# A change to a kernel

A Trainium2 kernel in raw Bass. Each change is traced through the code before it is run; then its result is given, and at the end why.

## The inputs

From the reference program:

~~~python
kernel_name = 'mk_flamingo_gated_d2_seqx_r8_b286d2'
~~~

The reference program's inputs, by name, type and shape:

~~~text
x: float32 [4, 256, 128]
ctx_512: float32 [4, 512, 64]
g_xattn: float32 [2]
g_ffn: float32 [2]
L0_xattn_Wk: float32 [128, 128]
L0_xattn_bk: float32 [128]
L0_xattn_Wq: float32 [128, 128]
L0_xattn_bq: float32 [128]
L0_xattn_Wv: float32 [128, 128]
L0_xattn_bv: float32 [128]
L0_xattn_Wck: float32 [64, 128]
L0_xattn_bck: float32 [128]
L0_xattn_Wcq: float32 [128, 128]
L0_xattn_bcq: float32 [128]
L0_xattn_Wcv: float32 [64, 128]
L0_xattn_bcv: float32 [128]
L0_xattn_Wp: float32 [128, 128]
L0_xattn_bp: float32 [128]
L0_ffn_gate_w: float32 [8, 128]
L0_ffn_wi_gate: float32 [8, 512, 128]
L0_ffn_wi_up: float32 [8, 512, 128]
L0_ffn_wo: float32 [8, 128, 512]
L1_xattn_Wq: float32 [128, 128]
L1_xattn_bq: float32 [128]
L1_xattn_Wk: float32 [64, 128]
L1_xattn_bk: float32 [128]
L1_xattn_Wv: float32 [64, 128]
L1_xattn_bv: float32 [128]
L1_ffn_Wg: float32 [8, 128]
L1_ffn_bg: float32 [8]
L1_ffn_w1: float32 [8, 256, 128]
L1_ffn_w2: float32 [8, 128, 128]
~~~

## The kernel

This version passes the check below. Parts that the changes do not touch are left out, as marked.

~~~python
import math
from contextlib import ExitStack
import concourse.bass as bass
from concourse import mybir
F32 = mybir.dt.float32
BF16 = mybir.dt.bfloat16
U32 = mybir.dt.uint32
ALU = mybir.AluOpType
ACT = mybir.ActivationFunctionType
AX = mybir.AxisListType
P = 128
BANK = 512
# ... lines 13 to 18 left out
def flamingo_gated_kernel(nc, a, out):
    B, S, D = a["x"].shape
    SC, DC = a["ctx_512"].shape[1:]
# ... lines 22 to 24 left out
    NT = B * S // P
# ... lines 26 to 29 left out
    E = a["L0_ffn_gate_w"].shape[0]
# ... lines 31 to 39 left out
    KW = S + SC
# ... lines 41 to 48 left out
    with ctx:
        def sb(name, shape, dt=F32):
            return ctx.enter_context(nc.sbuf_tensor(name, shape, dt))
        def sem(name):
            return ctx.enter_context(nc.semaphore(name))
        x_sb = sb("x_sb", [P, NT, D])
# ... lines 55 to 75 left out
        tanh_g = sb("tanh_g", [P, 4])
        gw_rows = sb("gw_rows", [E, 2, D])
        gw_t = sb("gw_t", [P, 2, E])
        ident = sb("ident", [P, P])
# ... lines 80 to 83 left out
        ones_b = sb("ones_b", [P, KW], BF16)
# ... lines 85 to 103 left out
        N_P_PARTS = P_BATCHES * 3 * XW // (2 * BANK)
        N_P_MORE = NPT - 2 * (2 * XW // BANK) - N_P_PARTS
        p_more = sb("p_more", [P, N_P_MORE * BANK])
        p_slots = [x.rearrange("p (s n) -> p s n", n=BANK)[:, i, :]
                   for x, m in ((qk[:, :, :].rearrange("p s n -> p (s n)"), 2 * XW // BANK),
                                (qk_r[:, :, :].rearrange("p s n -> p (s n)"), 2 * XW // BANK),
                                (p_more[:, :], N_P_MORE),
                                (parts[:, 0:P_BATCHES].rearrange("p b c n -> p (b c n)")[:, 0:N_P_PARTS * 2 * BANK]
                                 .bitcast(F32), N_P_PARTS)) for i in range(m)]
        ot_sb = sb("ot_sb", [P, BANK])
# ... lines 114 to 121 left out
        x1_sb = sb("x1_sb", [P, NT, D])
        c_sb = x1_sb[:, :, :].rearrange("p t (u d) -> p (t u) d", d=DC)
# ... lines 124 to 129 left out
        w_top = sb("w_top", [P, 2, NT])
# ... lines 131 to 169 left out
        hh1 = q_place(0, 2 * BANK).rearrange("p (s k) -> p s k", s=2)
# ... lines 171 to 173 left out
        got = sb("got", [P, 2, NT, D])
        bv_wide = got[:, 0, 0, :]
        k1_t = q_place(AFTER_HH + 6 * D, NC * P)
        sg = qk_r[:, :, SC:SC + BANK]
        acc = k_place(3, 0, NT * D).rearrange("p (t d) -> p t d", t=NT)
        v1 = q_place(AFTER_HH + 6 * D + NC * P, NC * D).rearrange("p (t d) -> p t d", t=NC)
        q1_t = qk[:, :, SC:SC + BANK]
        def q1_of(first, end):
            return q1_t[:, first // (BANK // P), first % (BANK // P) * P:first % (BANK // P) * P + (end - first) * P]
        raw1 = raw1_f.rearrange("p (e m d) -> p e m d", e=E, m=3)
        w1_t = k_place(0, 0, E * 3 * P).rearrange("p (e m f) -> p e m f", e=E, m=3)
        p1 = qk[:, :, 0:SC]
        p1_t = qk_r[:, :, 0:SC]
# ... lines 187 to 192 stand in the diff
        in_x = [sem(f"in_x{i}") for i in range(2)]
        in_ctx = [sem(f"in_ctx{i}") for i in range(2)]
        in_wck = sem("in_wck")
        in_wq = sem("in_wq")
        in_w = sem("in_w")
        wide_in = sem("wide_in")
        in_late = sem("in_late")
# ... lines 200 to 204 left out
        stats_in = [sem(f"stats_in{i}") for i in range(4)]
        rstd_in = [sem(f"rstd_in{i}") for i in range(4)]
        h_in = [sem(f"h_in{i}") for i in range(4)]
# ... lines 208 to 235 left out
        x1_in = sem("x1_in")
# ... lines 237 to 252 left out
        got_in = [[sem(f"got_in{s}{k}") for k in range(2)] for s in range(3)]
# ... lines 254 to 257 left out
        wt_in = [sem(f"wt_in{i}") for i in range(2)]
# ... lines 259 to 262 left out
        dn_taken = [sem(f"dn_taken{i}") for i in range(2)]
        kv1_full = sem("kv1_full")
        kv1_act = sem("kv1_act")
        q1_full = sem("q1_full")
        q1_act = sem("q1_act")
        sc1_full = sem("sc1_full")
        nm1_in = sem("nm1_in")
        p1_in = sem("p1_in")
        p1t_full = sem("p1t_full")
# ... lines 272 to 277 stand in the diff
        def linker(eng, s):
            count = [0]
            def link(ins):
                count[0] += 1
                ins.then_inc(s, 1)
                eng.wait_ge(s, count[0])
            return link
# ... lines 285 to 319 left out
        turn_at = {u[1]: i for i, u in enumerate(pass1) if u[0] == "turn"}
        turn_at[NPART - 1] = len(pass1)
        split_after = {b: max(i for i, u in enumerate(pass1) if u[0] != "turn" and u[1] == b)
# ... lines 323 to 331 left out
        NHT = TOK // BANK
        TPH = BANK // P
        EARLY = 3 * QT
        EARLY_AT = dict(rows=81, project=83, turn=89, router=91, count=94)
        BACK = ((0, 2), (2, 4), (4, 8))
        ROWS_AT, QUERIES_AT = 1, 2
        def groups_of(i):
            return {0: ((0, 2), (2, 4), (4, 8)), 1: ((0, EARLY), (EARLY, 8)), 2: BACK}.get(i, ((0, 4), (4, 8)))
        def expert_weights(e):
# ... lines 341 to 346 stand in the diff
        N_ZERO = 2
        FAR = 1.0e6
        N_CONSTS = 14
        DOWN_AFTER = 1
        KV1_BANK = [2, 3, 4, 5] * 2
        N_IN_LATE = 10
        N_IN_WCK, N_IN_WQ, N_IN_W = 2, 6, 7
        UNITS1 = [(s, e) for s in range(NHT) for e in range(E)]
        CHOOSE_AFTER, WEIGH_AFTER = 2, 3
        HALF_AFTER, ROUTER_AFTER = 1, 2
        DN_BANK = [6, 7, 1, 0]
        W_BANK = [2, 4, 5, 6]
# ... lines 359 to 365 stand in the diff
        def gate_up_bank(i, m):
            return bank(GU_BANK[i % 3] + m)[:, 0:SLOTS]
        def down_bank(e, t):
            return bank(LAST_DOWN[t] if e == E - 1 else 6)
        WEIGH_AT = 16
        def taken_after(i):
            return 0 if i < WEIGH_AFTER else min(i, 2 * (i - WEIGH_AFTER) + 1)
# ... lines 373 to 375 left out
        PIECE, TPP = BANK // LAST_PIECES, TPH // LAST_PIECES
# ... lines 377 to 416 left out
        def _(sp):
            x_in, c_in = a["x"].rearrange("b (t p) d -> p (b t) d", p=P), a["ctx_512"].rearrange("b (t p) d -> p (b t) d", p=P)
            sp.dma_start(x_sb[:, 0:QT, :], x_in[:, 0:QT, :]).then_inc(in_x[0], 16)
# ... lines 420 to 422 left out
            sp.dma_start(x_sb[:, QT:NT, :], x_in[:, QT:NT, :]).then_inc(in_x[1], 16)
            sp.dma_start(c_sb[:, CT:NC, :], c_in[:, CT:NC, :]).then_inc(in_ctx[1], 16)
            def pad(b):
                for r in (M_ROW, M_ROW + 1):
                    sp.dma_start(every(kcat, b, r), ones_b[:, :]).then_inc(pad_in[b], 16)
# ... lines 428 to 448 left out
            def load_late():
# ... lines 450 to 454 left out
                load(b1_row[:, :], a["L1_xattn_bq"].unsqueeze(0))
                for w, n in ((w1_k, "k"), (w1_v, "v")):
                    load(w[0:DC, :], a["L1_xattn_W" + n])
                    load(w[DC:DC + 1, :], a["L1_xattn_b" + n].unsqueeze(0))
                assert count[0] == N_IN_LATE, count[0]
            def load_experts(b):
                if b < 3:
                    sp.wait_ge(s2_full, 3 * H * (b + 1))
                for e in (2 * b, 2 * b + 1):
                    for m, w in enumerate(expert_weights(e)):
# ... lines 465 to 469 left out
            for n in range(NPART):
# ... lines 471 to 486 left out
                if n in (3, 4):
                    for rows, w in zero_rows[n - 3:n - 2]:
                        n_each = rows.shape[0] * rows.shape[1] // P // w
                        sp.dma_start(rows.rearrange("r d -> (r d)").rearrange("(p m w) -> p m w", p=P, w=w),
                                     zeros[:, 0:w].unsqueeze(1).to_broadcast([P, n_each, w])).then_inc(zeroed, 16)
# ... lines 492 to 510 left out
            for s, (first, end) in enumerate(BACK):
                for k in range(2):
                    sp.dma_start(got[:, k, first:end, :], back[k, :, first:end, :]).then_inc(got_in[s][k], 16)
            out_v = out.rearrange("b (t p) d -> p (b t) d", p=P)
            done_tiles = [(0, TPH)] + [(TPH + c * TPP, TPH + (c + 1) * TPP) for c in range(LAST_PIECES)]
            for n, (first, end) in enumerate(done_tiles):
                sp.wait_ge(dn_taken[1], E if n == 0 else LAST_UNIT + n)
                sp.dma_start(out_v[:, first:end, :], x_sb[:, first:end, :]).then_inc(stored, 16)
            sp.wait_ge(stored, 16 * len(done_tiles))
        @block.gpsimd
        def _(pool):
# ... lines 522 to 529 left out
            link(pool.memset(ident[:, :], 0.0))
            const(pool.affine_select(out=ident[:, :], in_=ident[:, :], pattern=[[-1, P]], compare_op=ALU.not_equal,
# ... lines 532 to 534 left out
            pool.memset(ones_b[:, :], 1.0).then_inc(zero_in, 1)
            def rstd_group(i, first, end):
                tiles = slice(first, end)
                pool.wait_ge(stats_in[i], end)
# ... lines 539 to 549 left out
            const(pool.tensor_copy(ident_b[:, :], ident[:, :]))
# ... lines 551 to 554 left out
            const(pool.affine_select(out=upto_b[:, :], in_=ones_b[:, 0:P], pattern=[[1, P]], compare_op=ALU.is_ge,
# ... lines 556 to 564 left out
            link(pool.tensor_scalar(rank_off[:, :], rank_off[:, :], CAPACITY - 0.5, float(TOK), ALU.is_ge, ALU.mult))
            const(pool.tensor_scalar(rank_off[:, :], rank_off[:, :], -1.0, None, ALU.add))
# ... lines 567 to 579 left out
            def normalise(n):
                pool.wait_ge(rec_in, n + 1)
                link(pool.tensor_tensor(o_n[:, n % 2].rearrange("p k h d -> p (k h) d"),
                                        o_sb[:, n % 2].rearrange("p k h d -> p (k h) d")[:, :, 0:HD],
                                        o_rec[:, n % 2].rearrange("p k h -> p (k h)").unsqueeze(2)
                                        .to_broadcast([P, 2 * QT * QUAD, HD]), ALU.mult))
                b, at = n // (H // QUAD), n % (H // QUAD) * QUAD * HD
                pool.tensor_tensor(y_sb[:, QT * b:QT * (b + 1), at:at + QUAD * HD],
                                   o_n[:, n % 2, 0:QT].rearrange("p t h d -> p t (h d)"),
                                   o_n[:, n % 2, QT:2 * QT].rearrange("p t h d -> p t (h d)"),
                                   ALU.add).then_inc(y_in, 1)
            def add_bias():
                pool.wait_ge(in_late, 16 * N_IN_LATE)
                pool.wait_ge(tanh_in, 1)
                link(pool.tensor_tensor(b_p[:, :], b_p[:, :], bp_v[:, :], ALU.add))
                link(pool.tensor_scalar(bp_g[:, :], b_p[:, :], tanh_g[:, 0:1], None, ALU.mult))
                pool.tensor_tensor(x1_sb[:, :, :], x_sb[:, :, :], bp_g[:, :].unsqueeze(1).to_broadcast([P, NT, D]),
                                   ALU.add).then_inc(xb_in, 1)
# ... lines 598 to 606 left out
            for n in range(SPLIT_POOL, NPART - 1):
                head = next(x for x in range(0, NHEAD, 2) if pass1_before(3 * x // 2) > split_after[n])
                split_before.setdefault(head, []).append(n)
            for head in range(NHEAD):
# ... lines 611 to 618 left out
                if head % QUAD == 1 and 3 * QUAD <= head < (TAIL + 3) * QUAD:
                    normalise(head // QUAD - 3)
# ... lines 621 to 627 left out
            pool.wait_ge(zeroed, 16 * N_ZERO)
            pool.wait_ge(put_in, 1)
            for i in range(2 * EARLY):
                if i == RSTD_PUT:
                    rstd_group(1, *groups_of(1)[1])
                put(i // 2, i % 2)
            pool.wait_ge(put_in, 2)
# ... lines 635 to 640 stand in the diff
                for t in range(NST):
                    if e == E - 1 and t > 0:
                        pool.wait_ge(dn_taken[0], E + t)
                    m = ST_ROWS[t]
                    pool.indirect_dma_start(out=rows_back[:, :],
                                            out_offset=bass.IndirectOffsetOnAxis(ap=back_at[0:m, e, t:t + 1], axis=0),
                                            in_=eo[0:m, e % 2, t, :], in_offset=None, bounds_check=last_back,
# ... lines 648 to 653 left out
        def _(act):
# ... lines 655 to 660 left out
            act.dma_start(w_ck[DC:DC + 1, :], a["L0_xattn_bck"].unsqueeze(0)).then_inc(in_wck, 16)
            for c, name in ((B_Q, "bq"), (B_CQ, "bcq"), (B_K, "bk")):
                act.dma_start(b_rows[c:c + 1, :], a["L0_xattn_" + name].unsqueeze(0)).then_inc(in_wq, 16)
            act.wait_ge(consts, 2)
            act.activation(table[:, :], half_neg[:, 0:1], ACT.Exp)
            def split_middle(b):
                act.wait_ge(rest_in, b + 1)
                act.activation(parts[:, b, 1, :], qk_r[:, b % 2, :], ACT.Copy).then_inc(mid_in, 1)
            for j, (kind, i) in enumerate(jobs):
                if j == job_at("k", 0) + 1:
                    load(w_v[:, :], a["L0_xattn_Wv"])
                    load(bv_col[:, :], a["L0_xattn_bv"].unsqueeze(1))
                    load(w_cv[0:DC, :], a["L0_xattn_Wcv"])
                    load(w_cv[DC:DC + 1, :], a["L0_xattn_bcv"].unsqueeze(0))
# ... lines 675 to 690 left out
                if kind == "ct":
                    act.activation(c_t[0:DC, i * BANK:(i + 1) * BANK], src[0:DC, :], ACT.Copy).then_inc(job_act, 1)
                elif kind == "xt":
                    act.activation(h_t[:, i * S:(i + 1) * S], src[:, 0:S], ACT.Copy).then_inc(job_act, 1)
                elif kind == "bias":
                    act.activation(b_col[:, :], src[:, 0:3], ACT.Copy).then_inc(job_act, 1)
# ... lines 697 to 704 left out
                elif kind == "bv":
                    act.activation(bp_v[:, :], src[:, 0:D], ACT.Copy).then_inc(job_act, 1)
                elif kind == "v":
                    act.activation(v_aug[:, QT * i:QT * (i + 1), :, 0:HD],
                                   src[:, 0:QT * D].rearrange("p (t h d) -> p t h d", t=QT, h=H),
                                   ACT.Copy).then_inc(job_act, 1)
                elif kind == "cv":
                    act.activation(v_aug[:, NT + CT * i:NT + CT * (i + 1), :, 0:HD],
                                   src.rearrange("p (t h d) -> p t h d", t=CT, h=H), ACT.Copy).then_inc(job_act, 1)
                else:
                    act.activation(dst[:, QW + S:XW], src[:, :], ACT.Copy).then_inc(job_act, 1)
                    if i >= SPLIT_DVE:
                        act.wait_ge(job_act, taken_count(j))
                        act.activation(parts[:, i, 0, :], dst, ACT.Copy).then_inc(high_act, 1)
            act.wait_ge(in_w, 16 * N_IN_W)
            act.activation(tanh_g[:, :], gates[:, :], ACT.Tanh).then_inc(tanh_in, 1)
            def take_values(n):
# ... lines 722 to 724 left out
                act.activation(ot_sb[:, :], bank(O_BANK), ACT.Copy).then_inc(ot_in, 1)
            act.wait_ge(parts_in, B)
            parts_under = {}
            for i in range(N_P_PARTS):
                for n in range(i * 2 * BANK // (3 * XW), ((i + 1) * 2 * BANK - 1) // (3 * XW) + 1):
                    if n not in parts_under.values():
                        parts_under[NPT - N_P_PARTS + i] = n
            def take_sums(n):
# ... lines 733 to 735 left out
                act.activation(o_sb[:, n % 2], s2_bank(ot_place[n]).rearrange("p (k h c) -> p k h c", k=2 * QT, h=QUAD)
                               [:, :, :, 0:HA], ACT.Copy).then_inc(p_in, 1)
            for u in range(3 * NHEAD):
                head, w = 2 * (u // 6) + u % 2, (S + P if u % 6 < 2 else BANK)
# ... lines 740 to 751 left out
            def take_ht(i):
                act.wait_ge(ht_full[i], 1)
                act.activation(h_t[:, 0:BANK], bank(0), ACT.Copy).then_inc(ht_act[i], 1)
# ... lines 755 to 757 left out
            def take_weights(e, j):
# ... lines 759 to 762 left out
                act.activation(w_t[e][:, j, :], bank(W_BANK[k % N_W]), ACT.Copy).then_inc(wt_in[0], 1)
            def routed_experts():
                def take_down(e):
# ... lines 766 to 768 left out
                    act.activation(eo[:, e % 2, 0:2], bank(6)[:, 0:2 * D].rearrange("p (t d) -> p t d", t=2), ACT.Copy)
                    for side in range(2):
                        ins = act.activation(eo[0:HALF, e % 2, 2, side * HALF:(side + 1) * HALF],
                                             bank(6)[side * HALF:(side + 1) * HALF, 2 * D:2 * D + HALF], ACT.Copy)
                    ins.then_inc(dn_taken[0], 1)
# ... lines 774 to 778 left out
                def take_last_down(t):
# ... lines 780 to 782 left out
                    if t < NST - 1:
                        ins = act.activation(eo[:, (E - 1) % 2, t], down_bank(E - 1, t)[:, t * D:(t + 1) * D], ACT.Copy)
                    else:
                        for side in range(2):
                            ins = act.activation(eo[0:HALF, (E - 1) % 2, 2, side * HALF:(side + 1) * HALF],
                                                 down_bank(E - 1, 2)[side * HALF:(side + 1) * HALF, 2 * D:2 * D + HALF],
                                                 ACT.Copy)
                    ins.then_inc(dn_taken[0], 1)
# ... lines 791 to 822 left out
            for j in range(2 * B):
                act.wait_ge(kv1_full, j + 1)
                src = bank(KV1_BANK[j])
                if j < B:
                    act.activation(k1_t[:, j * BANK:(j + 1) * BANK], src, ACT.Copy).then_inc(kv1_act, 1)
                else:
                    dst = v1[:, CT * (j - B):CT * (j - B + 1), :]
                    act.activation(dst, src.rearrange("p (t d) -> p t d", t=CT), ACT.Copy).then_inc(kv1_act, 1)
            routed_experts()
            act.activation(table[:, :], half_neg[:, 0:1], ACT.Exp)
            def take_weights1(e):
                act.wait_ge(tr_full[1], e + 1)
                act.activation(w1_t[:, e], bank(W1_BANK[e])[:, 0:3 * P].rearrange("p (m f) -> p m f", m=3),
                               ACT.Copy).then_inc(wt_in[1], 1)
            def take_rows(s):
                first, end = BACK[s]
                act.wait_ge(ht_full[2], s + 1)
                act.activation(h_t[:, first * P:end * P], bank(HT_BANK)[:, 0:(end - first) * P],
                               ACT.Copy).then_inc(ht_act[2], 1)
            def take_queries(s):
                first, end = BACK[s]
                act.wait_ge(q1_full, s + 1)
                act.activation(q1_of(first, end), bank(Q1_BANK)[:, 0:(end - first) * P], ACT.Identity,
                               bias=b1_col[:, :]).then_inc(q1_act, 1)
            def exp1(t):
                act.wait_ge(nm1_in, t + 1)
                if t >= 2:
                    act.wait_ge(p1t_full, t - 1)
                act.activation(p1[:, t % 2, :], bank(t % 2), ACT.Exp, bias=s1_nmax[:, t:t + 1],
                               accum_out=s1_sum[:, t:t + 1]).then_inc(p1_in, 1)
            def take_turned1(t):
                act.wait_ge(p1t_full, t + 1)
# ... lines 855 to 867 stand in the diff
                take_turned1(t)
                if t == ROWS_AT:
                    take_rows(2)
                if t == QUERIES_AT:
                    take_queries(2)
            dense_experts()
        @block.vector
        def _(dve):
            link = linker(dve, dve_step)
            def permute(dst, src):
                dve.tensor_copy(dst.rearrange("k (par d pair) -> k par d pair", pair=PAIR, par=PAR),
                                src[:, :].rearrange("k (pair par d) -> k par d pair", pair=PAIR, par=PAR))\
                   .then_inc(perm_in, 1)
            def halves(s):
                return range(s * TPH, (s + 1) * TPH)
            def padded_variance(i, first, end):
                dve.tensor_scalar(ln_rstd[:, first:end], ln_mv[:, first:end, 1], EPS, None,
                                  ALU.add).then_inc(stats_in[i], end - first)
            def statistics(i, s, x):
                tiles = range(*groups_of(i)[s])
                for t in tiles:
                    ins = dve.bn_stats(ln_stats[:, t, :], x[:, t, :])
                link(ins)
                for t in tiles:
                    ins = dve.bn_aggr(ln_mv[:, t, :], ln_stats[:, t, :])
                link(ins)
                padded_variance(i, *groups_of(i)[s])
            def normalise(i, s, x):
                dve.wait_ge(rstd_in[i], s + 1)
                for t in range(*groups_of(i)[s]):
                    dve.tensor_scalar(h_sb[:, t, :], x[:, t, :], ln_mv[:, t, 0:1], ln_rstd[:, t:t + 1],
                                      ALU.subtract, ALU.mult).then_inc(h_in[i], 1)
            dve.memset(zeros[:, :], 0.0).then_inc(zero_in, 1)
            dve.wait_ge(in_x[0], 16)
            statistics(0, 0, x_sb)
            dve.wait_ge(in_wck, 16 * N_IN_WCK)
            permute(w_perm[0:DC + 1, 3, :], w_ck)
            normalise(0, 0, x_sb)
# ... lines 906 to 909 left out
            statistics(0, 1, x_sb)
# ... lines 911 to 924 left out
            statistics(0, 2, x_sb)
            normalise(0, 1, x_sb)
            dve.wait_ge(job_act, taken_count(job_at("q", 0)))
            split(0, 0, QW, False)
            normalise(0, 2, x_sb)
# ... lines 930 to 957 left out
            for i, u in enumerate(pass1):
# ... lines 959 to 984 left out
            def divide_last(n):
# ... lines 986 to 989 left out
                link(dve.tensor_tensor(o_n[:, n % 2], turned[:, :, :, 0:HD],
                                       o_rec[:, n % 2].unsqueeze(3).to_broadcast([P, 2 * QT, QUAD, HD]), ALU.mult))
                b, at = n // (H // QUAD), n % (H // QUAD) * QUAD * HD
                dve.tensor_tensor(y_sb[:, QT * b:QT * (b + 1), at:at + QUAD * HD],
                                  o_n[:, n % 2, 0:QT].rearrange("p t h d -> p t (h d)"),
                                  o_n[:, n % 2, QT:2 * QT].rearrange("p t h d -> p t (h d)"),
                                  ALU.add).then_inc(y_tail, 1)
# ... lines 997 to 1000 left out
            def add_projected(number, place, at, first, end):
                rows = x1_sb[:, first:end, :].rearrange("p t d -> p (t d)")
                dve.wait_ge(proj_full, number)
                dve.scalar_tensor_tensor(out=rows, in0=bank(place)[:, at:at + (end - first) * P], scalar=tanh_g[:, 0:1], in1=rows,
                                         op0=ALU.mult, op1=ALU.add).then_inc(x1_in, 1)
            def take_ht(i):
                dve.wait_ge(ht_full[i], 2)
                dve.tensor_copy(h_t[:, BANK:TOK], bank(1)).then_inc(ht_dve[i], 1)
            def choose(layer, group=0, first=0, end=NT):
# ... lines 1010 to 1014 left out
                else:
                    link(dve.tensor_tensor(lg[:, tiles, :], src, b_g[:, :].unsqueeze(1).to_broadcast([P, n, E]), ALU.add))
# ... lines 1017 to 1024 left out
                link(dve.tensor_tensor(pick[:, :, tiles, :],
                                       iota_e[:, :].unsqueeze(1).unsqueeze(1).to_broadcast([P, 2, n, E]),
                                       top_f[:, :, tiles].unsqueeze(3).to_broadcast([P, 2, n, E]), ALU.is_equal))
                if layer == 0:
                    dve.tensor_copy(pick_b[:, :, tiles, :], pick[:, :, tiles, :]).then_inc(pick_in, 1)
            def weigh(layer):
                dve.wait_ge(e_gap_in[layer], 1)
                link(dve.tensor_scalar(w_top[:, 1, :], e_gap[:, :], 1.0, None, ALU.add))
                link(dve.reciprocal(w_top[:, 0, :], w_top[:, 1, :]))
                link(dve.tensor_tensor(w_top[:, 1, :], w_top[:, 0, :], e_gap[:, :], ALU.mult))
            def combine():
                link(dve.scalar_tensor_tensor(out=pick[:, :, :, :].rearrange("p k t e -> p (k t) e"),
                                              in0=pick[:, :, :, :].rearrange("p k t e -> p (k t) e"),
                                              scalar=tanh_g[:, 3:4],
                                              in1=w_top[:, :, :].rearrange("p k t -> p (k t)").unsqueeze(2)
                                              .to_broadcast([P, 2 * NT, E]), op0=ALU.mult, op1=ALU.mult))
                link(dve.tensor_tensor(comb[:, :, :], pick[:, 0, :, :], pick[:, 1, :, :], ALU.add))
            def flat(x):
                return x[:, :, :].rearrange("p k t -> p (k t)")
            def route(group, first, end):
# ... lines 1045 to 1047 left out
                link(dve.scalar_tensor_tensor(out=of(slot_base), in0=of(top_f), scalar=float(SLOTS),
                                              in1=of(slot_base), op0=ALU.mult, op1=ALU.add))
                dve.wait_ge(count_full, group + 1)
                link(dve.tensor_tensor(chosen[:, :, first:end, :],
                                       bank(COUNT_BANK[group])[:, 0:2 * n * E].rearrange("p (k t e) -> p k t e", k=2, t=n),
                                       pick[:, :, first:end, :], ALU.mult))
                link(dve.tensor_reduce(of(cnt), chosen[:, :, first:end, :], AX.X, ALU.add))
                dve.tensor_scalar(of(valid), of(cnt), float(CAPACITY) + 0.5, None, ALU.is_le)
                link(dve.tensor_tensor(of(slot), of(slot_base), of(cnt), ALU.add))
                link(dve.scalar_tensor_tensor(out=of(put_f), in0=of(valid), scalar=-FAR, in1=of(slot),
                                              op0=ALU.mult, op1=ALU.add))
                link(dve.tensor_scalar(of(put_f), of(put_f), FAR, None, ALU.add))
                dve.tensor_copy(of(put_at), of(put_f)).then_inc(put_in, 1)
# ... lines 1061 to 1067 stand in the diff
                for rows, tiles in ((slice(0, P), slice(0, 2)), (slice(0, ST_ROWS[2]), slice(2, NST))):
                    number = xs[rows, :, tiles, D]
                    f, n = back_f[rows, :, tiles], tiles.stop - tiles.start
                    link(dve.tensor_scalar(f, number, 0.0, FAR, ALU.is_equal, ALU.mult))
                    link(dve.tensor_tensor(f, f, number, ALU.add))
                    link(dve.tensor_tensor(f, f, rank_off[rows, tiles].unsqueeze(1)
                                           .to_broadcast([rows.stop, E, n]), ALU.add))
                    dve.tensor_copy(back_at[rows, :, tiles], f).then_inc(back_in, 1)
            def routed_experts():
# ... lines 1077 to 1079 left out
                def hidden(i, e, f, first, end):
                    dve.wait_ge(sg_in[0], i + 1)
                    dve.tensor_tensor(hh[:, e % 2, f, first:end], gate_up_bank(i, 1)[:, 0:end - first],
                                      sg[:, i % 2, 0:end - first], ALU.mult).then_inc(hh_in[0], 1)
# ... lines 1084 to 1087 left out
                            take_rows(e + 1)
                        if f == 0 and e >= 2:
                            dve.wait_ge(dn_full[0], e - 1)
                        hidden(NF0 * e + f, e, f, 0, SLOTS)
                    if e == 0:
                        ways_back()
                dve.wait_ge(dn_full[0], E - 2)
# ... lines 1095 to 1106 stand in the diff
                    at = s * TPH + t
                    return dve.scalar_tensor_tensor(out=x_sb[:, at, :] if e == E - 1 else acc[:, at, :],
                                                    in0=bank(DN_BANK[(n + c) % 4])[:, t * P:(t + 1) * P],
                                                    scalar=comb[:, at, e:e + 1],
                                                    in1=x1_sb[:, at, :] if e == 0 else acc[:, at, :],
                                                    op0=ALU.mult, op1=ALU.add)
                def take_down(n):
                    s, e = UNITS1[n]
                    dve.wait_ge(dn_full[1], n + 1)
                    if e > 0:
                        dve.wait_ge(dn_taken[1], n)
                    for t in range(TPH):
                        ins = add_down(n, t)
                    ins.then_inc(dn_taken[1], 1)
                for i in range(LAST_UNIT):
# ... lines 1122 to 1124 left out
                    dve.tensor_tensor(hh1[:, i % 2, :], bank(3 + 2 * (i % 2)), sg[:, i % 2, :],
                                      ALU.mult).then_inc(hh_in[1], 1)
                    if i == 0:
                        normalise(3, 1, x1_sb)
# ... lines 1129 to 1138 left out
                for c in range(LAST_PIECES):
                    cols = slice(c * PIECE, (c + 1) * PIECE)
                    dve.wait_ge(sg_in[1], n + c + 1)
                    dve.tensor_tensor(hh1[:, n % 2, cols], bank(3 + 2 * ((n + c) % 2))[:, cols], sg[:, n % 2, cols],
                                      ALU.mult).then_inc(hh_in[1], 1)
                    if c == 0:
                        take_down(n - 1)
                dve.wait_ge(dn_taken[1], n)
                for c in range(LAST_PIECES):
# ... lines 1148 to 1150 left out
                    ins.then_inc(dn_taken[1], 1)
# ... lines 1152 to 1162 left out
            dve.wait_ge(x1_in, 2)
            statistics(1, 0, x1_sb)
            divide_last(TAIL + 1)
            normalise(1, 0, x1_sb)
# ... lines 1167 to 1177 left out
            dve.wait_ge(x1_in, 3)
            statistics(1, 1, x1_sb)
            normalise(1, 1, x1_sb)
# ... lines 1181 to 1188 left out
            def row_statistics(t):
                dve.wait_ge(x3_in, t + 1)
                ins = dve.bn_stats(ln_stats[:, t, :], x1_sb[:, t, :])
                if t % TPH == TPH - 1:
                    link(ins)
                    for n in range(t + 1 - TPH, t + 1):
                        ins = dve.bn_aggr(ln_mv[:, n, :], ln_stats[:, n, :])
                    link(ins)
# ... lines 1197 to 1202 stand in the diff
                    row_statistics(t - 1)
                if t % TPH == TPH - 1:
                    row_statistics(t)
            def reciprocal1(t):
# ... lines 1207 to 1230 stand in the diff
                    normalise(3, 0, x1_sb)
            add_values(NT - 1)
            dense_experts()
        @block.tensor
        def _(pe):
            pe.wait_ge(consts, 1)
            def project(j):
# ... lines 1238 to 1242 left out
                if kind == "xt":
                    for t in range(QT * i, QT * i + QT):
                        pe.wait_ge(h_in[0], t + 1)
                        ins = pe.transpose(dst[:, (t % QT) * P:(t % QT + 1) * P], h_sb[:, t, :], ident[:, :])
                elif kind == "ct":
                    pe.wait_ge(in_ctx[min(i, 1)], 16)
                    for t in range(4 * i, 4 * i + 4):
                        ins = pe.transpose(dst[0:DC, (t % 4) * P:(t % 4 + 1) * P], c_sb[:, t, :], ident[:, :])
                elif kind == "bias":
                    pe.wait_ge(perm_in, 5)
                    ins = pe.transpose(dst[:, 0:3], b_perm[:, :], ident[0:3, 0:3])
# ... lines 1254 to 1293 left out
            def pass1_unit(i):
# ... lines 1295 to 1309 left out
                if kind != "cross":
                    w = BANK // heads
                    for turn in range(2):
                        for n in range(heads):
                            for par in range(PAR):
                                rows = slice(64 * par, 64 * par + 64)
                                shift = slice(64 * (1 + par - turn), 64 * (1 + par - turn) + P)
                                pe.matmul(bank(first + par)[:, (n + 1) * w - P:(n + 1) * w], ident_w[rows, shift],
                                          mask_w[rows, shift], start=(turn == 0 and n == 0), stop=False,
                                          skip_group_check=True)
                for n in range(heads):
                    for par in range(PAR):
                        half = slice(64 * par, 64 * par + 64)
                        q, k = qcat[half, b, heads * g + n], kcat[half, b, heads * g + n]
# ... lines 1324 to 1326 left out
                        elif kind == "late":
                            ins = pe.matmul(dst[:, n * S:(n + 1) * S], q[:, P:S], k[:, 0:S], start=False, stop=True,
                                            skip_group_check=True)
                        else:
                            ins = pe.matmul(dst[:, n * P:(n + 1) * P], q[:, 0:P], k[:, 0:P], start=False, stop=True,
                                            skip_group_check=True)
                ins.then_inc(s1_full, 1)
            def scores2(step):
# ... lines 1335 to 1341 left out
                for c in range(2):
                    for par in range(PAR):
                        half = slice(64 * par, 64 * par + 64)
                        dst, q, k = s2_bank(s2_place[2 * step + par]), qcat[half, b, g], kcat[half, b, g]
# ... lines 1346 to 1355 left out
            def values(n, r, heads=range(QUAD)):
# ... lines 1357 to 1368 left out
                for j in heads:
# ... lines 1370 to 1379 left out
                    ins = pe.matmul(bank(o_bank(n))[32 * j:32 * j + HA, cols], v_aug[:, v, h, :], p,
                                    start=r in (0, 2), stop=r in (1, ROUNDS - 1), skip_group_check=True)
                if r == ROUNDS - 1 and heads[-1] == QUAD - 1:
                    ins.then_inc(pv_done, 1)
            def turn_values(n):
# ... lines 1385 to 1394 left out
                for k in range(2 * QT):
                    ins = pe.transpose(dst[:, k * P:(k + 1) * P], ot_sb[:, k * P:(k + 1) * P], ident[:, :])
# ... lines 1397 to 1410 left out
            def turn_rows(src, ready, full, place, first, end):
                for t in range(first, end):
                    ready(t)
                    ins = pe.transpose(bank(place)[:, (t - first) * P:(t - first + 1) * P], src[:, t, :], ident[:, :])
# ... lines 1415 to 1420 left out
            def h_ready(t):
                pe.wait_ge(h_in[1], t + 1)
# ... lines 1423 to 1434 left out
            def count_rows(group, first, end):
# ... lines 1436 to 1438 left out
                pe.matmul(dst, upto_b[:, :], pick_b[:, :, first:end, :], start=True, stop=False, skip_group_check=True)
                for d in range(1, end):
                    skip = max(d - first, 0)
                    ins = pe.matmul(dst[:, :, skip:n, :], ones_b[:, 0:P], pick_b[:, :, first + skip - d:end - d, :],
                                    start=False, stop=(d == end - 1), skip_group_check=True)
                ins.then_inc(count_full, 1)
            def route_early(step):
                if step == EARLY_AT["rows"]:
# ... lines 1447 to 1449 left out
                    for layer in range(2):
                        pe.transpose(bank(1)[:, GW_AT + layer * E:GW_AT + (layer + 1) * E], gw_rows[:, layer, :],
                                     ident[0:E, 0:E])
                    pe.transpose(bank(1)[:, GW_AT + 2 * E:GW_AT + 2 * E + 1], b1_row[:, :], ident[0:1, 0:1])
# ... lines 1454 to 1486 left out
            def transpose_weights(e, j):
# ... lines 1488 to 1490 left out
                if k >= N_W:
                    pe.wait_ge(wt_in[0], k - N_W + 1)
                for f in range(NF0):
                    ins = pe.transpose(bank(W_BANK[k % N_W])[:, f * P:(f + 1) * P], raw[e][:, j, f, :], ident[:, :])
# ... lines 1495 to 1507 left out
            def transpose_half(i, s):
                for t in range(TPH):
                    pe.wait_ge(h_in[i], s * TPH + t + 1)
                    ins = pe.transpose(bank(s)[:, t * P:(t + 1) * P], h_sb[:, s * TPH + t, :], ident[:, :])
                ins.then_inc(ht_full[i], 1)
            def router():
                for t in range(NT):
                    pe.wait_ge((ht_act if t < TPH else ht_dve)[3], 1)
# ... lines 1516 to 1518 left out
            def routed_experts():
                def transpose_rows(e):
# ... lines 1521 to 1523 left out
                    for t in range(NST):
                        m = ST_ROWS[t]
                        ins = pe.transpose(bank(7)[:, t * P:t * P + m], xs[0:m, e, t, 0:D], ident[0:m, 0:m])
                    ins.then_inc(xt_full, 1)
                def go_down(e):
                    pe.wait_ge(wt_in[0], 3 * (e + 1))
                    if e > 0:
                        pe.wait_ge(dn_taken[0], e)
# ... lines 1532 to 1536 left out
                    for f in range(NF0):
                        for side in range(2):
                            first = f * P + side * HALF
                            ins = pe.matmul(down_bank(e, 2)[side * HALF:(side + 1) * HALF, 2 * D:2 * D + HALF],
                                            hh[:, e % 2, f, 2 * P:SLOTS], w_t[e][:, 2, first:first + HALF],
                                            start=(f == 0), stop=(f == NF0 - 1), skip_group_check=True)
# ... lines 1543 to 1548 left out
                def last_down(t):
                    e = E - 1
                    pe.wait_ge(hh_in[0], NF0 * (e + t + 1))
                    pe.wait_ge(dn_taken[0], e + (t == 2))
                    dst = down_bank(e, t)
                    for f in range(NF0):
# ... lines 1555 to 1557 left out
                        else:
                            for side in range(2):
                                first = f * P + side * HALF
                                ins = pe.matmul(dst[side * HALF:(side + 1) * HALF, 2 * D:2 * D + HALF],
                                                hh[:, e % 2, f, 2 * P:SLOTS], w_t[e][:, 2, first:first + HALF],
                                                start=(f == 0), stop=(f == NF0 - 1), skip_group_check=True)
# ... lines 1564 to 1579 left out
                for e in range(E - 1):
                    for f in range(NF0):
                        i = NF0 * e + f
                        if f == 0:
                            pe.wait_ge(wt_in[0], max(3 * e + 2, W_LAST[2] + 1))
# ... lines 1585 to 1587 left out
                        if i == 1:
                            pe.wait_ge(wt_in[0], 3 * E)
# ... lines 1590 to 1598 left out
            def dense_experts():
                def go_down(n):
                    s, e = UNITS1[n]
                    pe.wait_ge(hh_in[1], n + 1)
                    if n >= 4:
                        pe.wait_ge(dn_taken[1], n - 3)
                    if n < 4 and DN_BANK[n] == LG_BANK[1][0]:
                        pe.wait_ge(gap_in[1], 1)
                    for t in range(TPH):
# ... lines 1608 to 1610 left out
                for i, (s, e) in enumerate(UNITS1[:LAST_UNIT]):
# ... lines 1612 to 1617 left out
                    for m in range(2):
                        ins = pe.matmul(bank(2 + 2 * (i % 2) + m), w1_t[:, e, m, :],
                                        h_t[:, s * BANK:(s + 1) * BANK], start=True, stop=True)
# ... lines 1621 to 1630 left out
                for c in range(LAST_PIECES):
                    first = s * BANK + c * PIECE
# ... lines 1633 to 1638 left out
                for c in range(LAST_PIECES):
                    pe.wait_ge(hh_in[1], n + c + 1)
                    pe.wait_ge(dn_taken[1], n + c - 3)
# ... lines 1642 to 1651 left out
            def context(j):
                if j >= 4:
                    pe.wait_ge(kv1_act, j - 3)
                elif KV1_BANK[j] in W_LAST:
                    pe.wait_ge(wt_in[0], W_LAST[KV1_BANK[j]] + 1)
# ... lines 1657 to 1661 left out
                        tok = (CT * (j - B) + c) * P
                        ins = pe.matmul(dst[:, c * P:(c + 1) * P], c_t[:, tok:tok + P], w1_v[:, :],
                                        start=True, stop=True)
                ins.then_inc(kv1_full, 1)
            for j in range(2 * B):
                context(j)
            routed_experts()
            pe.wait_ge(raw1_in, 16 * 3)
            pe.wait_ge(wt_in[0], 3 * E)
            def turn_weights1(e):
                if e >= 4:
                    pe.wait_ge(wt_in[1], e - 3)
                for m in range(3):
                    ins = pe.transpose(bank(W1_BANK[e])[:, m * P:(m + 1) * P], raw1[:, e, m, :], ident[:, :])
# ... lines 1676 to 1682 stand in the diff
                    pe.wait_ge(ht_act[2], s)
                for t in range(first, end):
                    pe.wait_ge(h_in[2], t + 1)
                    ins = pe.transpose(bank(HT_BANK)[:, (t - first) * P:(t - first + 1) * P], h_sb[:, t, :], ident[:, :])
                ins.then_inc(ht_full[2], 1)
            def queries1(s):
                first, end = BACK[s]
# ... lines 1690 to 1692 left out
                pe.matmul(bank(Q1_BANK)[:, 0:(end - first) * P], w1_q[:, :], h_t[:, first * P:end * P],
                          start=True, stop=True).then_inc(q1_full, 1)
            def scores1(t):
                pe.wait_ge(q1_act, next(s + 1 for s, (first, end) in enumerate(BACK) if t < end))
                if t >= 2:
                    pe.wait_ge(p1_in, t - 1)
                b = t // QT
                pe.matmul(bank(t % 2), q1_of(t, t + 1), k1_t[:, b * SC:(b + 1) * SC],
                          start=True, stop=True).then_inc(sc1_full, 1)
            def values1(t):
# ... lines 1703 to 1726 stand in the diff
            queries1(1)
            for t in range(NT):
                if 0 < t < NT - 1:
                    scores1(t + 1)
                pe.wait_ge(p1_in, t + 1)
                if t >= 2:
                    pe.wait_ge(p1t_in, t - 1)
                elif t == 0:
                    pe.wait_ge(wt_in[1], E)
                for c in range(CT):
                    ins = pe.transpose(bank(2 + t % 2)[:, c * P:(c + 1) * P], p1[:, t % 2, c * P:(c + 1) * P], ident[:, :])
                ins.then_inc(p1t_full, 1)
                if t == QUERIES_AT:
                    queries1(2)
                if t >= 1:
                    values1(t - 1)
                if t == ROWS_AT:
                    turn_back(2)
            transpose_half(3, 0)
# ... lines 1746 to 1768 left out
~~~

## The check

Each version is built for the chip and then run in the instruction-level simulator with its race detector on. The run must end, and the outputs must be finite and agree with the reference within bounds. A version can fail by a data race, a semaphore race, a deadlock, NaN or inf, wrong values, a read of memory that it has not written, or a refusal by the build. The simulator fills memory that was never written with NaN and refuses most reads of bytes that still belong to an earlier tile.

## Change 1, to the kernel above

~~~diff
--- before.py
+++ after.py
@@ -187,6 +187,8 @@
         s1_nmax = sb("s1_nmax", [P, NT])
         s1_sum = sb("s1_sum", [P, NT])
         s1_rec = sb("s1_rec", [P, NT])
+        def diagonals(k, half):
+            return (p1, p1_t)[half][:, k, :].rearrange("p (t m) -> p t m", m=P)
         psum = ctx.enter_context(nc.psum_tensor("psum", [P, 8 * BANK], F32))
         def bank(i, n=1):
             return psum[:, i * BANK:(i + n) * BANK]
@@ -272,6 +274,10 @@
         p1t_in = sem("p1t_in")
         o1_full = sem("o1_full")
         stored = sem("stored")
+        weighed = sem("weighed")
+        diag_in = sem("diag_in")
+        sum_full = sem("sum_full")
+        x2_in = sem("x2_in")
         dve_step = sem("dve_step")
         act_step = sem("act_step")
         pool_step = sem("pool_step")
@@ -341,6 +347,8 @@
             return [a["L0_ffn_wi_gate"][e].rearrange("(n f) d -> f n d", f=P),
                     a["L0_ffn_wi_up"][e].rearrange("(n f) d -> f n d", f=P),
                     a["L0_ffn_wo"][e].rearrange("d (n f) -> d n f", f=P)]
+        def back_sums():
+            return bank(4, 2).rearrange("p (t d) -> p t d", d=D)
         block = ctx.enter_context(nc.Block())
         O_BANK = 7
         TAKE_AT = 9
@@ -359,7 +367,8 @@
         N_W = len(W_BANK)
         W_LAST = {b: max(k for k in range(3 * E) if W_BANK[k % N_W] == b) for b in W_BANK}
         HT_BANK, Q1_BANK = 7, 6
-        W1_BANK = [2, 3, 4, 5] * 2
+        W1_BANK = [2, 3, 0, 1] * 2
+        SUM_BANK = 4
         LAST_DOWN = [6, 7, 6]
         LAST_DOWN_AFTER = 2
         GU_BANK = [2, 4, 0]
@@ -635,6 +644,12 @@
             for t in range(EARLY, NT):
                 for k in range(2):
                     put(t, k)
+            pool.wait_ge(weighed, 1)
+            for half in range(2):
+                for k in range(2):
+                    pool.tensor_tensor(diagonals(k, half), ident[:, :].unsqueeze(1).to_broadcast([P, TPH, P]),
+                                       w_top[:, k, half * TPH:(half + 1) * TPH].unsqueeze(2).to_broadcast([P, TPH, P]),
+                                       ALU.mult).then_inc(diag_in, 1)
             pool.wait_ge(back_in, 2)
             for e in range(E):
                 pool.wait_ge(dn_taken[0], e + 1)
@@ -855,13 +870,20 @@
                 if t >= 2:
                     act.wait_ge(o1_full, t - 1)
                 act.activation(p1_t[:, t % 2, :], bank(2 + t % 2), ACT.Copy).then_inc(p1t_in, 1)
+            def take_sums1(s):
+                first, end = BACK[s]
+                act.wait_ge(sum_full, s + 1)
+                act.activation(x_sb[:, first:end, :], back_sums()[:, first:end, :], ACT.Copy).then_inc(x2_in, 1)
             for e in range(E):
                 take_weights1(e)
+            take_sums1(0)
             take_rows(0)
             take_queries(0)
+            take_sums1(1)
             take_rows(1)
             exp1(0)
             take_queries(1)
+            take_sums1(2)
             for t in range(NT):
                 if t + 1 < NT:
                     exp1(t + 1)
@@ -1061,7 +1083,7 @@
             def weigh_routed():
                 weigh(0)
                 link(dve.tensor_tensor(flat(w_top), flat(w_top), flat(valid), ALU.mult))
-                link(dve.tensor_scalar(flat(w_top), flat(w_top), tanh_g[:, 2:3], None, ALU.mult))
+                dve.tensor_scalar(flat(w_top), flat(w_top), tanh_g[:, 2:3], None, ALU.mult).then_inc(weighed, 1)
             def ways_back():
                 for e in range(E):
                     dve.wait_ge(xs_in[e], 16 * 2)
@@ -1095,12 +1117,6 @@
                 for t in range(NST):
                     for f in range(NF0):
                         hidden(NF0 * (E - 1 + t) + f, E - 1, f, t * P, t * P + ST_ROWS[t])
-            def add_back(s, k):
-                dve.wait_ge(got_in[s][k], 16)
-                for t in range(*BACK[s]):
-                    ins = dve.scalar_tensor_tensor(out=x_sb[:, t, :], in0=got[:, k, t, :], scalar=w_top[:, k, t:t + 1],
-                                                   in1=(x_sb if k else x1_sb)[:, t, :], op0=ALU.mult, op1=ALU.add)
-                link(ins)
             def dense_experts():
                 def add_down(n, t, c=0):
                     s, e = UNITS1[n]
@@ -1197,6 +1213,7 @@
                     padded_variance(3, t + 1 - TPH, t + 1)
             def add_values(t):
                 dve.wait_ge(o1_full, t + 1)
+                dve.wait_ge(x2_in, next(s + 1 for s, (first, end) in enumerate(BACK) if t < end))
                 dve.scalar_tensor_tensor(out=x1_sb[:, t, :], in0=bank(4 + t % 2)[:, 0:D], scalar=s1_rec[:, t:t + 1],
                                          in1=x_sb[:, t, :], op0=ALU.mult, op1=ALU.add).then_inc(x3_in, 1)
                 if t % TPH > 0:
@@ -1207,24 +1224,21 @@
                 dve.wait_ge(p1_in, t + 1)
                 link(dve.reciprocal(s1_rec[:, t:t + 1], s1_sum[:, t:t + 1]))
                 link(dve.tensor_tensor(s1_rec[:, t:t + 1], s1_rec[:, t:t + 1], tanh_g[:, 1:2], ALU.mult))
-            for k in range(2):
-                add_back(0, k)
-            statistics(2, 0, x_sb)
-            for k in range(2):
-                add_back(1, k)
-            normalise(2, 0, x_sb)
-            statistics(2, 1, x_sb)
-            add_back(2, 0)
-            normalise(2, 1, x_sb)
-            add_back(2, 1)
+            def back_statistics(s):
+                dve.wait_ge(sum_full, s + 1)
+                statistics(2, s, back_sums())
+            back_statistics(0)
+            normalise(2, 0, back_sums())
+            back_statistics(1)
+            normalise(2, 1, back_sums())
+            back_statistics(2)
             max1(0)
-            statistics(2, 2, x_sb)
             for t in range(NT):
                 if t + 1 < NT:
                     max1(t + 1)
                 reciprocal1(t)
                 if t == 0:
-                    normalise(2, 2, x_sb)
+                    normalise(2, 2, back_sums())
                 if t >= 1:
                     add_values(t - 1)
                 if t == NT - 2:
@@ -1676,7 +1690,19 @@
                 ins.then_inc(tr_full[1], 1)
             def unread(n):
                 for _ in range(n):
-                    pe.matmul(bank(0), ones_b[:, 0:P], ones_b[:, 0:BANK], start=True, stop=True)
+                    pe.matmul(bank(Q1_BANK), ones_b[:, 0:P], ones_b[:, 0:BANK], start=True, stop=True)
+            def begin_sums():
+                pe.wait_ge(x1_in, 3)
+                for t in range(NT):
+                    pe.matmul(back_sums()[:, t, :], ident[:, :], x1_sb[:, t, :], start=(t % TPH == 0), stop=False,
+                              skip_group_check=True)
+            def add_back(s, k):
+                pe.wait_ge(got_in[s][k], 16)
+                for t in range(*BACK[s]):
+                    ins = pe.matmul(back_sums()[:, t, :], diagonals(k, t // TPH)[:, t % TPH, :], got[:, k, t, :],
+                                    start=False, stop=(k == 1), skip_group_check=True)
+                if k == 1:
+                    ins.then_inc(sum_full, 1)
             def turn_back(s):
                 first, end = BACK[s]
                 if s > 0:
@@ -1703,24 +1729,31 @@
                 pe.wait_ge(p1t_in, t + 1)
                 if t >= 2:
                     pe.wait_ge(x3_in, t - 1)
+                else:
+                    pe.wait_ge(x2_in, len(BACK))
                 for c in range(CT):
                     ins = pe.matmul(bank(4 + t % 2)[:, 0:D], p1_t[:, t % 2, c * P:(c + 1) * P], v1[:, CT * (t // QT) + c, :],
                                     start=(c == 0), stop=(c == CT - 1))
                 ins.then_inc(o1_full, 1)
             for e in range(E):
                 turn_weights1(e)
+            pe.wait_ge(dn_taken[0], E + 2)
+            begin_sums()
+            pe.wait_ge(diag_in, 4)
+            add_back(0, 0)
+            unread(1)
+            add_back(0, 1)
+            unread(2)
+            add_back(1, 0)
+            add_back(1, 1)
+            pe.wait_ge(stats_in[2], 2)
             unread(4)
-            pe.wait_ge(got_in[0][0], 16)
-            unread(7)
-            pe.wait_ge(stats_in[2], 2)
-            unread(5)
             pe.wait_ge(rstd_in[2], 1)
-            unread(3)
-            pe.wait_ge(dn_taken[0], E + 2)
+            unread(1)
             turn_back(0)
-            unread(2)
+            add_back(2, 0)
             queries1(0)
-            unread(2)
+            add_back(2, 1)
             scores1(0)
             turn_back(1)
             scores1(1)
~~~

### Trace

1. The hunks, in order.
 - `diagonals(k, half)` is a view of `p1`/`p1_t` (`qk`, `qk_r`, columns 0:SC).
 - New semaphores: `weighed`, `diag_in`, `sum_full`, `x2_in`.
 - `back_sums()` views PSUM banks 4 and 5 as tiles of D columns.
 - `W1_BANK` becomes 2, 3, 0, 1.
 - Pool builds four diagonals after `weighed`.
 - ACT gains `take_sums1`, copying banks 4/5 to `x_sb` and raising `x2_in`.
 - DVE: `weigh_routed` raises `weighed` in place of a link, `add_back` goes, `add_values` waits on `x2_in`, and statistics and normalise read PSUM.
 - PE: `unread` writes bank 6; `begin_sums` and `add_back` build the sums; `values1` gains an `x2_in` wait; the driver order changes.

2. Shapes. `KV1_BANK` has eight entries for 2B, so B = 4. The tile loops and `BACK` ending at 8 give NT = 8, TPH = 4, D = 128. `bank(4, 2)` holds 1024 columns, or 8 tiles of 128: tiles 0–3 in bank 4, tiles 4–7 in bank 5. `diagonals` turns 512 columns into four 128×128 blocks. Each matmul has K = M = N = 128 and stays in one bank, so the operands fit.

3. Are the weight banks 0 and 1 free for `turn_weights1`? `GU_BANK = [2, 4, 0]` used them for gate and up. `last_down(2)` waits `hh_in[0] >= NF0*(e+t+1)`, which covers every hidden product, and precedes `turn_weights1` on PE. Those reads are finished. Later, `scores1(0)` writes bank 0 after `q1_act >= 1`; ACT raises that in `take_queries(0)`, behind all `take_weights1` calls in a strict FIFO. Closed.

4. `unread` on bank 6: the last reader is ACT's `take_last_down`. `pe.wait_ge(dn_taken[0], E + 2)` precedes the first `unread`, and E−1 earlier takes plus three last ones make E+2. `queries1(0)` follows all `unread` calls. That holds.

5. Diagonals: who writes, and before which read? Pool raises `diag_in` four times after `weighed`; PE waits `diag_in >= 4` before `add_back(0, 0)`. `weighed` sits on the last `w_top` write, so the removed link is replaced for this reader. Overwriting: `exp1(0)` writes `p1[:, 0]` after `nm1_in`, which needs `scores1(0)`, queued after every `add_back`. `take_turned1(0)` writes `p1_t` later still, after `p1t_full`. MATMULs complete in program order, so those reads have ended. What else lay in `qk` columns 0:SC before, beyond the printed `p_slots`, is in omitted lines.

6. Accumulation flags. `begin_sums` uses `start=(t % TPH == 0)`: t = 0 clears bank 4's bits, t = 4 clears bank 5's. Tiles 1–3 and 5–7 find clear bits and overwrite. Every `add_back` matmul has `start=False` and accumulates. The Trainium skill's PSUM page allows exactly this idiom for disjoint columns in a bank. Values come out as x1 + w0·got0 + w1·got1, as before.

7. Deadlock? PE: `add_back(0,1)` gives `sum_full` 1; DVE then raises `stats_in[2]` to 2 through `padded_variance`; PE passes, and Pool's rstd feeds `normalise`. ACT runs `take_sums1(0)`, `take_rows(0)`, `take_queries(0)`, so `q1_act` reaches 1 and `scores1(0)` goes. `sum_full` 3 comes from `add_back(2,1)`, ahead of `scores1(0)`; DVE's `back_statistics(2)` therefore finishes and `max1(0)` follows. `exp1(0)` and `take_sums1(2)` follow, giving `x2_in` 3 before `values1(0)`. No cycle in the printed order.

8. Late reuse of banks 4 and 5. `values1(0)` writes bank 4; ACT's reads are covered by `x2_in >= 3`, DVE's `normalise(2, 1)` by `h_in[2]` in `turn_back(1)`. `values1(1)` writes bank 5 columns 0:128, which is tile 4, while `normalise(2, 2, back_sums())` may read it. It is issued at t = 2, after `p1_in >= 3`; that needs `max1(2)`, behind `normalise(2, 2)` on DVE. Closed. `x1_sb` is overwritten only after `o1_full`, so the `begin_sums` reads are done.

9. Bank 4 between the first two groups: can PE write it while others read? `BACK` is `(0, 2), (2, 4), (4, 8)`, so groups 0 and 1 are both in bank 4. PE's stream is `add_back(0, 1)` (raises `sum_full` to 1), `unread(2)`, `add_back(1, 0)`, `add_back(1, 1)`. The only waits after that increment are `got_in[1][0]` and `got_in[1][1]`, which are DMA completions. They do not depend on DVE or ACT reading group 0. The wait `pe.wait_ge(stats_in[2], 2)` stands after `add_back(1, 1)`, too late to separate them.

10. The other side: at `sum_full >= 1` DVE starts `statistics(2, 0, back_sums())`, two `bn_stats` on tiles 0 and 1 in bank 4, and ACT starts `take_sums1(0)` on the same tiles. PE writes tiles 2 and 3 of the bank on all 128 partitions. Columns differ, but the PSUM page says collisions count per bank and quadrant, not per address. `unread(2)` touches bank 6 and delays PE without ordering anything. If `got_in[1]` has already arrived, the accesses overlap.

11. ACT's copy against DVE's reads: `take_sums1(s)` and `back_statistics(s)` wait for the same `sum_full` value and then read the same bank, with nothing between them. Groups 0 and 1 do so in bank 4, group 2 in bank 5. The skill counts a ScalarE read with a VectorE read of one bank and quadrant as a collision too. `normalise(2, 0)` reads bank 4 again, while later `add_back(2, ·)` is in bank 5 and harmless to it.

12. Does older code separate such uses? `last_down` waits `e + (t == 2)` before writing bank 6 columns from 2D while tile 0's columns are being taken: disjoint columns, yet ordered by bank. `max1` and `exp1` on one bank are ordered by `nm1_in`. The new code has no such line.

13. Remaining: `x_sb` has ACT as its new writer and `add_values` waits `x2_in` for its group; the final `x_sb` writes come later. `bn_stats` and `tensor_scalar` with one PSUM tensor are legal on VectorE, and fp32 `activation` from PSUM to SBUF is legal on ScalarE.

14. Weighing: dataflow, flags, values and termination hold in the printed lines. The fault met first is unordered access to bank 4 after `sum_full` 1: ACT against DVE, whose waits open together, and PE's group 1 writes against both. The forecast is a PSUM bank conflict; a detector comparing only bytes would let it pass.

Verdict before the run: it fails with a data race (chance of passing: 39 in 100).

### Result

The version failed with a data race.

~~~text
PsumBankConflict: PSUM bank conflict (core 0): DVE READ(psum) and the earlier PE WRITE(psum) both use PSUM bank 4, partitions 0-31, and nothing orders them: the earlier instruction is PE instruction #1866 and engine DVE is only synchronized with PE instructions through #1860.
Prior Instruction I-4960 :  PE Matmult out=[dt.float32@psum_set+2432:[[4096, 128], [1, 128]]] in=[dt.float32@got_set+1408:[[2048, 128], [1, 128]], dt.float32@qk_set+1664:[[2560, 128], [1, 128]]] start_tensor_calc=False stop_tensor_calc=True tile_size=(128, 128) tile_position=(0, 0)  update:S[sum_full]++1
Current Instruction I-2187 : DVE BNStats wait:S[sum_full]>=1 out=[dt.float32@ln_stats_set:[[48, 128], [1, 6]]] in=[dt.float32@psum_set+2048:[[4096, 128], [1, 128]]] 
~~~

## Trying a fix

Steps 9 to 11 found it. The PE write at +2432 is tile 3 of bank 4, the last of `add_back(1, 1)`, #1866; `sum_full` 1 covers only #1860, six instructions earlier. The DVE read at +2048 is tile 0. Both group 1's writes and ACT's copies need ordering after DVE's reads.

~~~diff
--- before.py
+++ after.py
@@ -877,11 +877,12 @@
             for e in range(E):
                 take_weights1(e)
-            take_sums1(0)
             take_rows(0)
             take_queries(0)
+            take_rows(1)
+            take_sums1(0)
             take_sums1(1)
-            take_rows(1)
             exp1(0)
             take_queries(1)
+            act.wait_ge(h_in[2], NT)
             take_sums1(2)
             for t in range(NT):
@@ -1745,4 +1746,5 @@
             add_back(0, 1)
             unread(2)
+            pe.wait_ge(h_in[2], BACK[0][1])
             add_back(1, 0)
             add_back(1, 1)
~~~

PE writes group 1 after `normalise(2, 0)`. `take_rows(1)` puts ACT's bank 4 copies behind `normalise(2, 1)`; `h_in[2]` at 8 puts its bank 5 copy behind `normalise(2, 2)`. That wait needs `p1_in` 1, raised by the earlier `exp1(0)`, and `max1(1)`, which needs only `scores1(1)`, so no cycle shows. The remaining risk is Pool's left-out `rstd_group` order, or a second conflict that this one hid. Chance of passing: 82 in 100.

The patched version passed the check.

The run confirms that the two edits together build, end without a reported conflict and give right values; neither was tested alone, nor on a chip. They cure the fault, giving up group 1's sums under DVE's work on group 0 and ACT's copies beside DVE's reads of the same bank. "`max1(1)`, which needs only `scores1(1)`" guesses at a left-out body, and the new wait also needs `rstd_in[2]` 3. `pe.wait_ge(stats_in[2], 2)` and `pe.wait_ge(rstd_in[2], 1)` are now redundant.

## Why change 1 failed

The rule comes from the message and the Trainium skill's PSUM page: two engines in one bank and quadrant need ordering, whatever the columns. Before the change DVE alone made these sums, in SBUF, and its statistics followed in its own stream behind `link(ins)`. A chip would be harmed when the accesses overlap: the page reports `PSUM_COLLISION` and wrong read data. That timing is not run.

The trace in hindsight. Steps 9 and 10 decided it. Step 11 is false for group 2: `take_sums1(2)` stands behind `exp1(0)` on ACT, whose `nm1_in` wait needs `max1(0)`, queued on DVE after `back_statistics(2)`, so those two reads are ordered. In bank 5 it is `normalise(2, 2, back_sums())` that nothing orders against that copy. Recounted: E−1+3 = E+2 `dn_taken` increments, and `stats_in[2]` at 2 after group `(0, 2)`.

The result settles the doubt in step 14 about a detector comparing only bytes: this one compares banks. Step 11's overlap of ACT and DVE in bank 4 is not named by the message; the patched version has neither it nor the one in bank 5, but no run tested them alone. Step 5 left the earlier contents of `qk` to omitted lines, and step 7's Pool part also rests on lines left out; the patched version's pass shows no fault in either.

To carry over. When sums accumulate in PSUM and are handed over group by group, look for a group still being written in the bank of one already handed to another engine, and for two engines that read one bank. Where they use the same quadrants, something must order them, whichever goes first; groups may share a bank when their uses are ordered, as in the patched version.
